# A change to a kernel

A Trainium2 kernel in Tile. Each change is traced through the code before it is run; then its result is given, and at the end why.

## The inputs

From the reference program:

~~~python
kernel_name = 'mk_cond_seq_d2_seqx_r4_2eda0f'
~~~

The reference program's inputs, by name, type and shape:

~~~text
x: float32 [128, 64, 256]
itok_B_0_2: int32 [128]
itok_B_0_15: int32 [128]
L0_cond_w1_nr: float32 [256, 256]
L0_cond_b1_nr: float32 [256]
L0_cond_w2_nr: float32 [256, 256]
L0_cond_b2_nr: float32 [256]
L0_cond_w1_tsr: float32 [256, 256]
L0_cond_b1_tsr: float32 [256]
L0_cond_w2_tsr: float32 [256, 256]
L0_cond_b2_tsr: float32 [256]
L0_cond_w1_sr: float32 [256, 512]
L0_cond_b1_sr: float32 [512]
L0_cond_w2_sr: float32 [512, 256]
L0_cond_b2_sr: float32 [256]
L0_cond_w3_sr: float32 [256, 256]
L0_cond_b3_sr: float32 [256]
L0_cond_gamma: float32 [256]
L0_cond_beta: float32 [256]
L1_cond_down_W: float32 [64, 256]
L1_cond_down_b: float32 [64]
L1_cond_up_W: float32 [256, 64]
L1_cond_up_b: float32 [256]
L1_cond_expert_W: float32 [16, 64, 64]
L1_cond_expert_b: float32 [16, 64]
L1_cond_domain_emb: float32 [16, 64]
L1_cond_ln_gamma: float32 [256]
L1_cond_ln_beta: float32 [256]
~~~

## The kernel

This version passes the check below.

~~~python
from contextlib import ExitStack
import numpy as np
import concourse.bass as bass
import concourse.bacc as bacc
import concourse.tile as tile
from concourse import mybir
from concourse.bass_utils import run_bass_kernel_spmd
F32 = mybir.dt.float32
F16 = mybir.dt.float16
I32 = mybir.dt.int32
U8 = mybir.dt.uint8
AF = mybir.ActivationFunctionType
ALU = mybir.AluOpType
AX = mybir.AxisListType
ET = mybir.EngineType
PSUM = bass.MemoryType.PSUM
P = 128
B, S, H, A, E = 128, 64, 256, 64, 16
SC = 64.0
EPS = 1e-5
NE = E + 2
LEAD = 5
NMAX = {"S": 32, "N": 34, "T": 32}
BASE = {"S": 0, "N": 32, "T": 66}
NT = 98
SLOTS = 4 * NT
FAR = 1000.0
BIG = 8192.0
YD = H + A
AHEAD = 3
LAST = 100
XBYTES = P * 2 * S * 4
UBYTES = P * 2 * H * 2
XMAX = (B - 1) * XBYTES
UMAX = (NE - 1) * UBYTES
class Pack:
    def __init__(self, **parts):
        self.at, n = {}, 0
        for k, a in parts.items():
            self.at[k] = (n, a.shape[1:])
            n += int(np.prod(a.shape[1:]))
        self.array = np.ascontiguousarray(
            np.concatenate([a.reshape(a.shape[0], -1) for a in parts.values()], axis=1)
        )
    def view(self, t, k):
        n, shape = self.at[k]
        v = t[:, n : n + int(np.prod(shape))]
        if len(shape) == 2:
            v = v.rearrange("p (a b) -> p a b", a=shape[0])
        return v
def layout(x, itok_B_0_2, itok_B_0_15, **w):
    f = lambda a: np.ascontiguousarray(np.asarray(a))
    w = {k.replace("L0_cond_", "").replace("L1_cond_", ""): f(v) for k, v in w.items()}
    two = lambda a: f(a.reshape(-1, P, a.shape[1]).transpose(1, 0, 2))
    col = lambda a: f(a.reshape(-1, P).T)
    rep = lambda a, n=P: f(np.broadcast_to(a.reshape(1, -1), (n, a.size)))
    r = np.arange(P, dtype=np.float32)
    packs = {
        "ids": Pack(cls=f(itok_B_0_2).reshape(B, 1), dom=f(itok_B_0_15).reshape(B, 1)),
        "pc": Pack(tri=(r[:, None] < r[None, :]).astype(np.float32), bid=r[:, None],
                   ident=np.eye(P, dtype=np.float32)),
        "pd": Pack(dwT=two(w["down_W"].T), gamc=col(w["gamma"]), betc=col(w["beta"]),
                   dwb=np.tile(w["down_b"], 2).reshape(P, 1), b1s=col(w["b1_sr"]), b2s=col(w["b2_sr"]),
                   b1n=col(w["b1_nr"]), b1t=col(w["b1_tsr"]), bos=col(w["b3_sr"]), bon=col(w["b2_nr"]),
                   bot=col(w["b2_tsr"])),
        "w1s": Pack(w=two(w["w1_sr"])),
        "wos": Pack(wo=two(w["w3_sr"]), woT=two(w["w3_sr"].T)),
        "w2s": Pack(w=two(w["w2_sr"])),
        "wn": Pack(w1=two(w["w1_nr"]), wo=two(w["w2_nr"]), woT=two(w["w2_nr"].T)),
        "wt": Pack(w1=two(w["w1_tsr"]), wo=two(w["w2_tsr"]), woT=two(w["w2_tsr"].T)),
        "rows": Pack(gam=rep(w["gamma"], 1), lng=rep(w["ln_gamma"], 1), lnb=rep(w["ln_beta"], 1)),
        "brow": Pack(n=rep(w["b2_nr"], 1), t=rep(w["b2_tsr"], 1), upb=rep(w["up_b"], 1), beta=rep(w["beta"], 1)),
        "ex": Pack(w=f(np.concatenate([w["expert_W"]] * 2, axis=1).transpose(1, 0, 2))),
        "eb": Pack(b=f(w["expert_b"].T), emb=f(w["domain_emb"].T)),
        "upT": Pack(w=f(np.concatenate([w["up_W"].T, w["up_W"].T], axis=0))),
    }
    arrays = {"xT": f(f(x).reshape(B, S, 2, P).transpose(0, 3, 2, 1)).reshape(B, P, 2 * S)}
    arrays.update({k: p.array for k, p in packs.items()})
    return arrays, packs
class Builder:
    def __init__(self, tc, nc, d, packs, out):
        self.tc, self.nc, self.d, self.packs, self.out = tc, nc, d, packs, out
    def sb(self, name, shape, dt=F32):
        return self.sp.tile(shape, dt, name=name)
    def load(self, name, eng=None, dt=F32, rows=None):
        src = self.d[name]
        n = rows or src.shape[0]
        t = self.sb("i_" + name, [n, src.shape[1]], dt)
        (eng or self.nc.sync).dma_start(t, src.to_broadcast([n, src.shape[1]]) if rows else src)
        pack = self.packs[name]
        return {k: pack.view(t, k) for k in pack.at}
    def build(self):
        tc = self.tc
        with ExitStack() as es:
            es.enter_context(tc.manual_schedule())
            self.sp = es.enter_context(tc.tile_pool(name="sp", bufs=1))
            self.pp = es.enter_context(tc.tile_pool(name="pp", bufs=1, space=PSUM))
            self.y = [self.pp.tile([P, 2, 512], F32, name=f"y{i}") for i in range(2)]
            self.hid = [self.pp.tile([P, 512], F32, name=f"hid{i}") for i in range(2)]
            self.pdTb = self.pp.tile([P, 4, P], F32, name="pdT")
            self.pdT = self.pdTb[:, 0]
            self.pup = self.pp.tile([P, 2, H], F32, name="pup")
            dp = es.enter_context(tc.tile_pool(name="dp", bufs=1, space=bass.MemoryType.DRAM))
            self.utd = dp.tile([NE, P, 2 * H], F16, name="utd")
            self.buffers()
            self.prologue()
            self.cascade()
    def buffers(self):
        t2 = lambda n, s, dt=F32: [self.sb(f"{n}{i}", s, dt) for i in range(2)]
        self.xr = [self.sb(f"xr{i}", [P, 4, 2 * S]) for i in range(AHEAD + 1)]
        self.xfirst = {(c, p): self.sb(f"xf{c}{p}", [P, 4, 2 * S]) for c in "NT" for p in range(AHEAD)}
        self.xh1, self.xl1 = t2("xh", [P, 2, 258], F16), t2("xl", [P, 2, 258], F16)
        self.xh, self.xl = ([t[:, :, 0:256] for t in ts] for ts in (self.xh1, self.xl1))
        self.g, self.gh, self.gl = t2("g", [P, 2, 256]), t2("gh", [P, 2, 256], F16), t2("gl", [P, 2, 256], F16)
        self.s1g = self.sb("s1g", [P, 4, 256])
        self.s1h, self.s1l = self.sb("s1h", [P, 4, 256], F16), self.sb("s1l", [P, 4, 256], F16)
        self.st = t2("st", [P, 12])
        self.v, self.rs, self.nm1 = t2("v", [P, 4]), t2("rs", [P, 4]), t2("nm1", [P, 2])
        self.ds = t2("ds", [P, 2, A])
        self.zt = t2("zt", [P, 2, H])
        self.hg, self.t1, self.t2 = t2("hg", [P, P]), t2("t1", [P, 2, P], F16), t2("t2", [P, 2, P], F16)
        self.u = t2("u", [P, 4, 2 * H], F16)
        self.y2, self.o = t2("y2", [P, 2, H]), t2("o", [P, 2, H])
        self.idx = {c: self.sb("idx" + c, [P, LEAD], I32) for c in "SNT"}
        self.lu = {c: self.sb("lu" + c, [1, 4], I32) for c in "SNT"}
        self.lf = self.sb("lf", [P, 1], F16)
    def split(self, src, hi, lo, scale=SC, dve=False):
        nc = self.nc
        if dve:
            nc.vector.tensor_scalar(hi, src, scale, None, ALU.mult)
        else:
            nc.scalar.activation(hi, src, AF.Copy, scale=scale)
        nc.vector.scalar_tensor_tensor(lo, src, scale, hi, ALU.mult, ALU.subtract)
    def split_pool(self, src, wide, hi, lo):
        nc = self.nc
        nc.scalar.activation(wide, src, AF.Copy, scale=SC)
        nc.scalar.activation(hi, src, AF.Copy, scale=SC)
        nc.gpsimd.tensor_tensor(lo, wide, hi, ALU.subtract)
    def prologue(self):
        nc, sb = self.nc, self.sb
        V = nc.vector
        ids = self.load("ids", dt=I32)
        pc = self.load("pc", eng=nc.scalar)
        exw = self.load("ex")["w"]
        upT = self.upT = self.load("upT", eng=nc.scalar)["w"]
        pd = self.pd = self.load("pd", eng=nc.scalar)
        w1s = self.load("w1s", eng=nc.scalar)["w"]
        w2s = self.load("w2s", eng=nc.scalar)["w"]
        self.ident, self.bid, self.tri = pc["ident"], pc["bid"], pc["tri"]
        rowS = sb("rowS", [P, 128])
        nc.gpsimd.iota(rowS, [[1, 128]], base=-int(FAR), channel_multiplier=0, allow_small_or_imprecise_dtypes=True)
        self.mhalf = sb("mhalf", [P, 4])
        nc.gpsimd.memset(self.mhalf, -0.5)
        warm = sb("warm", [P, 4])
        nc.scalar.activation(warm, self.mhalf, AF.Gelu)
        self.ut = sb("ut", [P, NE, 2 * H], F16)
        nc.gpsimd.memset(self.ut[A:P, :, H : 2 * H], 0.0)
        row = sb("row", [P, SLOTS])
        nc.gpsimd.iota(row, [[1, SLOTS]], base=0, channel_multiplier=0, allow_small_or_imprecise_dtypes=True)
        ones = sb("ones", [P, P])
        nc.gpsimd.memset(ones, 1.0)
        avg = sb("avg", [P, P])
        nc.gpsimd.memset(avg, 1.0 / H)
        base = sb("base", [P, 4])
        nc.gpsimd.memset(base[:, 0:1], 0.0)
        nc.gpsimd.memset(base[:, 1:2], 4.0 * BASE["N"])
        nc.gpsimd.memset(base[:, 2:3], 4.0 * BASE["T"])
        for i in range(2):
            nc.gpsimd.memset(self.t1[i][A:P], 1.0)
        self.W = {}
        for c in "NT":
            self.W[c + "b"] = sb("bias" + c, [P, YD], F16)
            nc.gpsimd.memset(self.W[c + "b"], 0.0)
        self.one16 = sb("one16", [P, P], F16)
        nc.gpsimd.memset(self.one16, 1.0)
        m = sb("m", [P, 4])
        V.tensor_scalar(m[:, 0:1], ids["cls"], 2, None, ALU.is_equal)
        bid16 = sb("bid16", [P, 1], F16)
        V.tensor_copy(bid16, self.bid)
        pr, pr2 = self.hid
        nc.tensor.matmul(pr[:, 0:1], self.tri, m[:, 0:1], start=True, stop=True)
        dS = sb("dS", [P, 1])
        V.scalar_tensor_tensor(dS, m[:, 0:1], -FAR, pr[:, 0:1], ALU.mult, ALU.add)
        oh = sb("oh", [P, SLOTS], F16)
        V.tensor_scalar(oh[:, 0:128], rowS, dS, None, ALU.is_equal)
        nc.tensor.matmul(pr2[0:1, 0:128], bid16, oh[:, 0:128], start=True, stop=True)
        self.tx = sb("tx", [1, 128], I32)
        V.tensor_scalar(self.tx, pr2[0:1, 0:128], float(XBYTES), None, ALU.mult)
        for p in range(AHEAD):
            self.fetch_x("S", p, self.values(self.tx[:, 4 * p : 4 * p + 4], XMAX))
            if p == 0:
                self.late_wos = self.load("wos")
        self.eb = self.load("eb")
        self.brow = self.load("brow", rows=33)
        rk, ms = sb("rk", [P, 8]), sb("ms", [P, 1])
        ti, ti2 = sb("ti", [P, 4], I32), sb("ti2", [P, 4], I32)
        tf = self.tf = sb("tf", [P, 4])
        cnt = sb("cnt", [P, 3])
        cnti = self.cnti = sb("cnti", [P, 6], I32)
        dest, ev = sb("dest", [P, 1]), sb("ev", [P, 4])
        ev16 = sb("ev16", [P, 1], F16)
        dg = sb("dg", [P, 2, A])
        dgc = self.dgc = sb("dgc", [P, 2, A])
        pdt = self.pdT
        b32 = sb("b32", [P, P], F16)
        self.idh, self.idl = sb("idh", [P, 2, P + A], F16), sb("idl", [P, 2, A], F16)
        def ranks():
            nc.tensor.matmul(pr[:, 0:4], self.tri, m, start=True, stop=True)
            nc.tensor.matmul(pr[:, 4:8], ones, m, start=True, stop=True)
        def average():
            for k in range(2):
                nc.tensor.matmul(pdt[:, 0:A], avg, dg[:, k], start=(k == 0), stop=(k == 1))
        ts, tt = V.tensor_scalar, V.tensor_tensor
        steps = [
            lambda: ts(m[:, 1:2], ids["cls"], 0, None, ALU.is_equal),
            lambda: ts(m[:, 2:3], ids["cls"], 1, None, ALU.is_equal),
            lambda: ts(ev[:, 0:1], ids["dom"], -1.0, float(E), ALU.max, ALU.min),
            lambda: V.tensor_reduce(ms, m[:, 0:3], AX.X, ALU.add),
            lambda: ts(ev[:, 1:2], ev[:, 0:1], -1.0, E + 1.0, ALU.is_equal, ALU.mult),
            lambda: ts(m[:, 3:4], ms, -1.0, 1.0, ALU.mult, ALU.add),
            ranks,
            lambda: ts(ev[:, 2:3], ev[:, 0:1], float(E), None, ALU.is_equal),
            lambda: ts(b32, self.bid.to_broadcast([P, P]), 32.0, -BIG, ALU.mult, ALU.add),
            lambda: tt(ev[:, 3:4], ev[:, 1:2], ev[:, 2:3], ALU.add),
            lambda: V.tensor_copy(rk, pr[:, 0:8]),
            lambda: tt(ev16, ev[:, 3:4], ev[:, 0:1], ALU.add),
            lambda: ts(ti, rk[:, 4:8], 3.0, None, ALU.add),
            lambda: tt(base[:, 0:3], base[:, 0:3], rk[:, 0:3], ALU.add),
            lambda: ts(ti2, ti, 2, None, ALU.arith_shift_right),
        ]
        steps2 = [
            lambda: V.tensor_copy(tf, ti2),
            lambda: ts(dg[:, 0], pd["dwT"][:, 0], pd["gamc"][:, 0:1], None, ALU.mult),
            lambda: ts(base[:, 3:4], tf[:, 1:2], 4.0, 4.0 * BASE["N"], ALU.mult, ALU.add),
            lambda: (ts(dg[:, 1], pd["dwT"][:, 1], pd["gamc"][:, 1:2], None, ALU.mult), average()),
            lambda: tt(base[:, 3:4], base[:, 3:4], rk[:, 3:4], ALU.add),
            lambda: V.tensor_copy(cnt, tf[:, 0:3]),
            lambda: tt(base, base, m, ALU.mult),
            lambda: tt(cnt[:, 1:2], tf[:, 1:2], tf[:, 3:4], ALU.add),
            lambda: V.tensor_reduce(dest, base, AX.X, ALU.add),
            lambda: ts(cnti[:, 0:3], cnt, float(LEAD), None, ALU.max),
            lambda: ts(oh, row, dest, None, ALU.is_equal),
            lambda: ts(cnti[:, 3:6], cnti[:, 0:3], 1, None, ALU.bitwise_and),
        ]
        for f in steps:
            f()
        ew = self.ew = sb("ew", [P, E, A], F16)
        nc.scalar.activation(ew, exw, AF.Copy, scale=SC)
        V.scalar_tensor_tensor(ew[A:P], exw[A:P], SC, ew[A:P], ALU.mult, ALU.subtract)
        self.uh, self.ul = sb("uh", [P, H], F16), sb("ul", [P, H], F16)
        self.split(upT, self.uh, self.ul)
        w1h, w1l = sb("w1sh", [P, 2, 2 * H], F16), sb("w1sl", [P, 2, 2 * H], F16)
        for k in range(2):
            self.split(w1s[:, k], w1h[:, k], w1l[:, k])
        self.W["S1"] = (w1h, w1l)
        self.b1 = sb("b1", [P, 4])
        bh, bl = self.xh1[0][:, :, 256], self.xl1[0][:, :, 256]
        V.tensor_copy(bh, pd["bos"])
        tt(bl, pd["bos"], bh, ALU.subtract)
        w2h, w2l = sb("w2sh", [P, 4, H], F16), sb("w2sl", [P, 4, H], F16)
        wide = sb("wide", [P, 4, H])
        self.expert_products(range(0, 3))
        for i in range(2):
            sl = slice(2 * i, 2 * i + 2)
            self.split_pool(w2s[:, sl], wide[:, sl], w2h[:, sl], w2l[:, sl])
            if i == 0:
                self.xsplit("S", 0)
        self.W["S2"] = (w2h, w2l)
        for f in steps2:
            f()
        nc.gpsimd.tensor_scalar(self.idh[:, 0, 0:P], self.ident, SC, None, ALU.mult)
        nc.gpsimd.tensor_scalar(self.idh[:, 1, A : A + P], self.ident, SC, None, ALU.mult)
        self.expert_splits(0)
        for k in range(2):
            tt(dgc[:, k], dg[:, k], pdt[:, 0:A], ALU.subtract)
        self.dest_ready = (row, oh, ev16, b32, bid16)
        self.expert_splits(1)
    def tables(self):
        nc, sb, V = self.nc, self.sb, self.nc.vector
        row, oh, ev16, b32, bid16 = self.dest_ready
        p1, p2 = self.pup.rearrange("p a b -> p (a b)"), self.pdTb.rearrange("p a b -> p (a b)")[:, 0:SLOTS]
        nc.tensor.matmul(p2[0:1], bid16, oh, start=True, stop=True)
        nc.tensor.matmul(p1[0:1, 0:SLOTS], ev16, oh, start=True, stop=True)
        self.tab = sb("tab", [1, NT + 1, 8], I32)
        nc.gpsimd.memset(self.tab[:, NT - AHEAD :, 0:4], 0)
        nc.gpsimd.memset(self.tab[:, 0, 4:8], 0)
        for o, ps, bytes_ in (
            (self.tab[:, 0 : NT - AHEAD, 0:4], p2[0:1, 4 * AHEAD :], XBYTES),
            (self.tab[:, 1:, 4:8], p1[0:1, 0:SLOTS], UBYTES),
        ):
            V.tensor_scalar(o, ps.rearrange("o (t j) -> o t j", j=4), float(bytes_), None, ALU.mult)
    def store_rows(self):
        nc, sb, V = self.nc, self.sb, self.nc.vector
        p1 = self.pdTb.rearrange("p a b -> p (a b)")
        r = sb("r32", [P, 1])
        for j in range(4):
            nc.gpsimd.iota(r[32 * j : 32 * j + 32], [[0, 1]], base=int(BIG), channel_multiplier=1,
                           allow_small_or_imprecise_dtypes=True)
        self.sidx = sb("sidx", [P, NT], I32)
        for j in range(4):
            s = slice(32 * j, 32 * j + 32)
            V.tensor_scalar(self.sidx[s], p1[s, 0:SLOTS].rearrange("p (t j) -> p t j", j=4)[:, :, j], r[s], None, ALU.add)
    def prep(self, c, w):
        self.split_first(c, w["w1"])
        self.out_products(c, w["woT"])
        self.out_weights(c, w["wo"])
    def out_products(self, c, woT):
        nc = self.nc
        pup = self.pup.rearrange("p a b -> p (a b)")
        for m in range(2):
            for k in range(2):
                nc.tensor.matmul(
                    pup[:, m * A : (m + 1) * A], woT[:, k, m * P : (m + 1) * P], self.dgc[:, k],
                    start=(k == 0), stop=(k == 1),
                )
        if c != "s":
            for k in range(2):
                nc.tensor.matmul(
                    pup[0:33, P : P + A], self.pd["bo" + c][:, k : k + 1].to_broadcast([P, 33]), self.dgc[:, k],
                    start=(k == 0), stop=(k == 1),
                )
    def out_weights(self, c, wo):
        sb, V = self.sb, self.nc.vector
        pup = self.pup.rearrange("p a b -> p (a b)")
        wd, br = sb(f"wd{c}", [P, 2, A]), sb(f"br{c}", [33, YD])
        V.tensor_copy(wd, pup[:, 0 : 2 * A].rearrange("p (m a) -> p m a", m=2))
        if c != "s":
            V.tensor_copy(br[:, P : P + A], pup[0:33, P : P + A])
        h, l = sb(f"wo{c}h", [P, 2, YD], F16), sb(f"wo{c}l", [P, 2, YD], F16)
        for s, o in ((slice(0, P), slice(0, P)), (slice(P, H), slice(P + A, YD))):
            self.split(wo[:, :, s], h[:, :, o], l[:, :, o], dve=True)
        self.split(wd, h[:, :, P : P + A], l[:, :, P : P + A], dve=True)
        self.W[c.upper() + "o"] = (h, l)
        if c == "s":
            return
        for s, o in ((slice(0, P), slice(0, P)), (slice(P, H), slice(P + A, YD))):
            V.tensor_copy(br[:, o], self.brow[c][:, s])
        bh, bl = sb(f"bh{c}", [33, YD], F16), sb(f"bl{c}", [33, YD], F16)
        self.split(br, bh, bl, dve=True)
        bias = self.W[c.upper() + "b"]
        V.tensor_copy(bias[0:1], bh[0:1])
        V.tensor_copy(bias[32:33], bl[32:33])
    def split_first(self, c, w):
        h, l = self.sb(f"w1{c}h", [P, 2, H], F16), self.sb(f"w1{c}l", [P, 2, H], F16)
        self.split(w, h, l)
        self.W[c.upper() + "1"] = (h, l)
    def factors(self):
        nc, V, row = self.nc, self.nc.vector, self.dest_ready[0]
        nn = NMAX["N"]
        nf = self.sb("nf", [P, nn])
        V.tensor_scalar(nf, row[:, 0:nn], self.tf[:, 1:2], None, ALU.is_lt)
        self.bn, self.nf16 = self.sb("bn", [P, 2, nn]), self.sb("nf16", [P, nn], F16)
        for k in range(2):
            V.tensor_scalar(self.bn[:, k], nf, self.pd["b1n"][:, k : k + 1], None, ALU.mult)
        V.tensor_copy(self.nf16, nf)
        self.sn = self.sb("sn", [P, nn])
        V.tensor_scalar(self.sn, nf, 1.0 / SC, None, ALU.mult)
    def expert_ps(self, i):
        t, b = ((0, 0), (1, 0), (0, 1), (1, 1), (0, 0), (1, 0), (1, 1), (1, 0))[i]
        return self.y[t][:, b].rearrange("p (e f) -> p e f", e=2)
    def expert_products(self, todo):
        nc, ew = self.nc, self.ew
        for i in todo:
            for j in range(2):
                w = ew[:, 2 * i + j]
                o = self.expert_ps(i)[:, j]
                for h in (0, A):
                    nc.tensor.matmul(o[h : h + A], w, self.uh, start=True, stop=False, tile_position=(0, h))
                for h in (0, A):
                    nc.tensor.matmul(o[h : h + A], w[0:A], self.ul[0:A], start=False, stop=True, tile_position=(0, h))
    def expert_splits(self, i):
        nc, ut = self.nc, self.ut
        s = slice(2 * i, 2 * i + 2)
        if i < E // 2:
            src, scale = self.expert_ps(i), 1.0 / SC
        else:
            src, scale = self.upT.unsqueeze(1).to_broadcast([P, 2, H]), SC
        nc.scalar.activation(ut[:, s, 0:H], src, AF.Copy, scale=scale)
        nc.vector.scalar_tensor_tensor(
            ut[0:A, s, H : 2 * H], src[0:A], scale, ut[0:A, s, 0:H], ALU.mult, ALU.subtract)
    def bias_operands(self):
        sb, V = self.sb, self.nc.vector
        self.bt, self.ub, self.dw2 = sb("bt", [A, NE]), sb("ub", [NE, H]), sb("dw2", [P, 2, 2, A])
        exb, emb = self.eb["b"], self.eb["emb"]
        V.tensor_tensor(self.bt[:, 0:E], exb, emb, ALU.add)
        V.tensor_copy(self.bt[:, E : E + 1], emb[:, 0:1])
        V.tensor_copy(self.bt[:, E + 1 : NE], emb[:, E - 1 : E])
        V.tensor_tensor(self.ub, self.brow["upb"][0:NE], self.brow["beta"][0:NE], ALU.add)
        for j in range(2):
            V.tensor_copy(self.dw2[:, :, j], self.pd["dwT"])
    def bias_products(self):
        nc = self.nc
        row, oh, ev16, b32, bid16 = self.dest_ready
        nc.tensor.matmul(self.pdTb.rearrange("p a b -> p (a b)")[:, 0:SLOTS], b32, oh, start=True, stop=True)
        nc.tensor.matmul(self.pup[0:NE, 0], self.bt, self.upT[0:A], start=True, stop=True)
        for k in range(2):
            nc.tensor.matmul(
                self.pup[:, 1, 0:1], self.dw2[:, k].rearrange("p a b -> p (a b)"), self.pd["betc"][:, k : k + 1],
                start=(k == 0), stop=(k == 1),
            )
    def biases(self):
        nc, sb, V, ut = self.nc, self.sb, self.nc.vector, self.ut
        self.db, bb = sb("db", [P, 1]), sb("bb", [NE, H])
        bbh, bbl = sb("bbh", [NE, H], F16), sb("bbl", [NE, H], F16)
        V.tensor_tensor(bb, self.pup[0:NE, 0], self.ub, ALU.add)
        V.tensor_tensor(self.db, self.pup[:, 1, 0:1], self.pd["dwb"], ALU.add)
        self.split(bb, bbh, bbl, dve=True)
        self.bb = bbh, bbl
    def read_counts(self):
        _, v = self.nc.values_load_multi_w_load_instructions(
            self.cnti[0:1, 0:6], min_val=0, max_val=max(NMAX.values()),
            skip_runtime_bounds_check_because="tile counts of at most 34",
        )
        self.counts = {
            c: self.nc.s_assert_within(n, LEAD, NMAX[c], skip_runtime_bounds_check_because="at least LEAD, see above")
            for c, n in zip("SNT", v[0:3])
        }
        self.odd = dict(zip("SNT", v[3:6]))
    def values(self, ap, hi, eng=ET.SP):
        _, v = self.nc.values_load_multi_w_load_instructions(
            ap, engines=[eng], min_val=0, max_val=hi,
            skip_runtime_bounds_check_because="batch numbers and expert rows worked out above",
        )
        return v
    def xbuf(self, c, p):
        return self.xfirst.get((c, p), self.xr[p % (AHEAD + 1)])
    def fetch_x(self, c, p, v):
        dst = self.xbuf(c, p)
        for j, n in enumerate(v):
            self.copy_from(dst[:, j], self.d["xT"], n, XBYTES)
    def copy_from(self, dst, src, start, size):
        src = src.rearrange("a p f -> (a p f)").bitcast(U8)[bass.ds(start, size)]
        self.nc.sync.dma_start(dst.bitcast(U8), src.rearrange("(p f) -> p f", p=P))
    def fetch_first(self, c, p):
        self.fetch_x(c, p, self.values(self.tab[:, BASE[c] + p - AHEAD, 0:4], XMAX))
    def fetch(self, c, p):
        v = self.values(self.tab[:, BASE[c] + p], XMAX)
        if p + AHEAD < NMAX[c]:
            self.fetch_x(c, p + AHEAD, v[0:4])
        return v[4:8]
    def fetch_u(self, c, p, v):
        for j in reversed(range(4)):
            e = self.nc.s_assert_within(v[j], 0, UMAX, skip_runtime_bounds_check_because="rows worked out above")
            dst = self.u[p % 2][:, j]
            if c == "S" and p < 2:
                self.nc.sync.dma_start(dst, self.ut[:, bass.ds(e // UBYTES, 1)].rearrange("p o f -> p (o f)"))
            else:
                self.copy_from(dst, self.utd, e, UBYTES)
    def xsplit(self, c, p):
        if p >= NMAX[c]:
            return
        nc = self.nc
        src = self.xbuf(c, p).rearrange("p j (k t) -> p k j t", k=2)
        h = self.xh[p % 2].rearrange("p k (j t) -> p k j t", j=4)
        l = self.xl[p % 2].rearrange("p k (j t) -> p k j t", j=4)
        if c == "S":
            for k in range(2):
                b = self.pd["bos"][:, k : k + 1]
                nc.scalar.activation(h[:, k], src[:, k], AF.Identity, bias=b)
                nc.vector.scalar_tensor_tensor(l[:, k], src[:, k], b, h[:, k], ALU.add, ALU.subtract)
        else:
            nc.scalar.activation(h, src, AF.Copy)
            nc.gpsimd.tensor_tensor(l, src, h, ALU.subtract)
    def mm3(self, out, w, m, rhs, nk):
        nc = self.nc
        (wh, wl), (rh, rl) = w, rhs
        order = [(a, rh, k) for k in range(nk) for a in (wh, wl)] + [(wh, rl, k) for k in range(nk)]
        for n, (a, b, k) in enumerate(order):
            nc.tensor.matmul(out, a[:, k, m * P : (m + 1) * P], b[:, k], start=(n == 0), stop=(n == 3 * nk - 1))
    def L1(self, c, p):
        nc = self.nc
        new = (c, p) == ("S", 0)
        x = (self.xh1[0], self.xl1[0]) if new else (self.xh[p % 2], self.xl[p % 2])
        for m in range(4 if c == "S" else 2):
            ps = self.hid[m % 2]
            if new:
                self.mm3(ps[:, 0:257], self.W["S1"], m, [t[:, :, 0:257] for t in x], 2)
                nc.vector.scalar_tensor_tensor(
                    self.b1[:, m : m + 1], ps[:, 256:257], -1.0 / SC, self.pd["b1s"][:, m : m + 1], ALU.mult, ALU.add)
            else:
                self.mm3(ps[:, 0:256], self.W[c + "1"], m, x, 2)
            ps = ps[:, 0:256]
            if c == "S":
                nc.scalar.activation(self.s1g[:, m], ps, AF.Gelu, bias=self.b1[:, m : m + 1], scale=1.0 / SC)
                if m % 2:
                    self.hl(*(t[:, m - 1 : m + 1] for t in (self.s1g, self.s1h, self.s1l)))
            elif c == "T":
                nc.scalar.activation(self.g[p % 2][:, m], ps, AF.Gelu, bias=self.pd["b1t"][:, m : m + 1], scale=1.0 / SC)
            else:
                nc.scalar.activation(
                    self.g[p % 2][:, m], ps, AF.Gelu, bias=self.bn[:, m, p : p + 1], scale=self.sn[:, p : p + 1])
    def hl(self, g, h, l):
        self.nc.scalar.activation(h, g, AF.Copy)
        self.nc.gpsimd.tensor_tensor(l, g, h, ALU.subtract)
    def ghi(self, p):
        self.nc.scalar.activation(self.gh[p % 2], self.g[p % 2], AF.Copy)
    def glo(self, p):
        self.nc.gpsimd.tensor_tensor(self.gl[p % 2], self.g[p % 2], self.gh[p % 2], ALU.subtract)
    def L2(self, p):
        nc = self.nc
        for m in range(2):
            ps = self.hid[m % 2][:, 0:256]
            self.mm3(ps, self.W["S2"], m, (self.s1h, self.s1l), 4)
            nc.scalar.activation(self.g[p % 2][:, m], ps, AF.Gelu, bias=self.pd["b2s"][:, m : m + 1], scale=1.0 / SC)
        self.ghi(p)
        self.glo(p)
    def X(self, c, p):
        nc = self.nc
        xh, xl = self.xh[p % 2], self.xl[p % 2]
        for par in range(2):
            y = self.y[p % 2][:, par]
            mm = lambda s, a, k, b, start=False: nc.tensor.matmul(
                y[:, s], a[:, k, par::2], b, start=start, stop=False)
            mid = slice(P, P + A)
            if c == "S":
                mm(slice(0, P + A), xh, 0, self.idh[:, 0], start=True)
                mm(slice(P + A, YD), xh, 1, self.idh[:, 1, A:])
                mm(mid, xh, 1, self.idh[:, 1, 0:A])
            else:
                f = self.one16
                if c == "N":
                    f = (self.lf if p >= LAST else self.nf16[:, p : p + 1]).to_broadcast([P, P])
                nc.tensor.matmul(y[:, 0:YD], f, self.W[c + "b"], start=True, stop=False)
                mm(slice(0, P + A), xh, 0, self.idh[:, 0])
                mm(slice(P, YD), xh, 1, self.idh[:, 1])
            for k in range(2):
                mm(mid, xh, k, self.idl[:, k])
            mm(slice(0, P + A), xl, 0, self.idh[:, 0])
            mm(slice(P, YD), xl, 1, self.idh[:, 1])
    def G(self, c, p):
        nc = self.nc
        wh, wl = self.W[c + "o"]
        gh, gl = self.gh[p % 2], self.gl[p % 2]
        for par in range(2):
            y = self.y[p % 2][:, par, 0:YD]
            order = [(gh, b, k) for k in range(2) for b in (wh, wl)] + [(gl, wh, k) for k in range(2)]
            for n, (a, b, k) in enumerate(order):
                nc.tensor.matmul(y, a[:, k, par::2], b[:, k], start=False, stop=(n == 5))
    def yv(self, p):
        y = self.y[p % 2][:, :, 0 : 2 * (P + A)].rearrange("p e (s c) -> p e s c", s=2)
        return y[:, :, :, 0:P]
    def stats1(self, p):
        V = self.nc.vector
        V.bn_stats(self.st[p % 2][:, 0:6], self.yv(p).rearrange("p e s c -> p s c e"))
    def var(self, back, fin):
        a, b = 0 if back else 2, 4 if fin else 2
        p = (back or fin)[1] % 2
        self.nc.vector.tensor_scalar(
            self.v[p][:, a:b], self.st[p][:, 2 + 3 * a : 3 * b : 3], 1.0 / H, SC * SC * EPS, ALU.mult, ALU.add)
    def pow(self, back, fin):
        a, b = 0 if back else 2, 4 if fin else 2
        p = (back or fin)[1] % 2
        self.nc.gpsimd.tensor_tensor(self.rs[p][:, a:b], self.v[p][:, a:b], self.mhalf[:, a:b], ALU.pow)
    def nmean1(self, p):
        self.nc.vector.scalar_tensor_tensor(
            self.nm1[p % 2], self.st[p % 2][:, 1:6:3], -1.0, self.rs[p % 2][:, 0:2], ALU.mult, ALU.mult)
    def dscale(self, p):
        for par in range(2):
            self.nc.scalar.activation(
                self.ds[p % 2][:, par], self.y[p % 2][:, par, P : P + A], AF.Copy, scale=self.rs[p % 2][:, par : par + 1],
            )
    def norm1(self, p):
        for par in range(2):
            self.nc.scalar.activation(
                self.zt[p % 2][:, par].rearrange("p (s c) -> p s c", s=2), self.yv(p)[:, par], AF.Identity,
                bias=self.nm1[p % 2][:, par : par + 1], scale=self.rs[p % 2][:, par : par + 1],
            )
    def dT(self, p):
        for par in range(2):
            self.nc.tensor.matmul(
                self.pdT[par * A : (par + 1) * A], self.ds[p % 2][:, par], self.ident, start=True, stop=True,
                tile_position=(0, par * A),
            )
    def dgelu(self, p):
        nc, t1, t2, g = self.nc, self.t1[p % 2], self.t2[p % 2], self.hg[p % 2]
        nc.scalar.activation(g, self.pdT, AF.Gelu, bias=self.db)
        for par, own in enumerate((slice(0, A), slice(A, P))):
            nc.scalar.activation(t2[own, par], g[own], AF.Copy)
        for par, own in enumerate((slice(0, A), slice(A, P))):
            nc.scalar.activation(t1[0:A, par], g[own], AF.Copy)
    def dlo(self, p):
        V, t2, g = self.nc.vector, self.t2[p % 2], self.hg[p % 2]
        for par, (own, other) in enumerate(((slice(0, A), slice(A, P)), (slice(A, P), slice(0, A)))):
            V.tensor_tensor(t2[other, par], g[own], t2[own, par], ALU.subtract)
    def up(self, p):
        nc = self.nc
        t1, t2, u = self.t1[p % 2], self.t2[p % 2], self.u[p % 2]
        for par in range(2):
            for n in range(2):
                for j in range(4):
                    s = slice(32 * j, 32 * j + 32)
                    o = self.pup[s, par]
                    if n == 0:
                        nc.tensor.matmul(o, t2[:, par, s], u[:, j, 0:H], start=True, stop=False, tile_position=(0, 32 * j))
                    else:
                        nc.tensor.matmul(
                            o, t1[0 : A + 2, par, s], u[0 : A + 2, j, H : 2 * H], start=False, stop=True,
                            tile_position=(0, 32 * j),
                        )
    def scaled(self, p):
        z = self.zt[p % 2]
        self.nc.vector.tensor_tensor(z, z, self.gam.unsqueeze(1).to_broadcast([P, 2, H]), ALU.mult)
    def second(self, p):
        self.nc.vector.tensor_tensor(self.y2[p % 2], self.zt[p % 2], self.pup, ALU.add)
    def stats2(self, p):
        V = self.nc.vector
        V.bn_stats(self.st[p % 2][:, 6:12], self.y2[p % 2].rearrange("p e c -> p c e"))
    def centred2(self, p):
        V, y2, st = self.nc.vector, self.y2[p % 2], self.st[p % 2]
        for par in range(2):
            V.scalar_tensor_tensor(
                y2[:, par], y2[:, par], st[:, 7 + 3 * par : 8 + 3 * par], self.lng, ALU.subtract, ALU.mult)
    def norm2(self, p):
        V, o, y2 = self.nc.vector, self.o[p % 2], self.y2[p % 2]
        for par in range(2):
            V.scalar_tensor_tensor(
                o[:, par], y2[:, par], self.rs[p % 2][:, 2 + par : 3 + par], self.lnb, ALU.mult, ALU.add)
    def store(self, c, p):
        if p >= LAST:
            k = self.tail.index(p)
            idx = self.idx[c][:, k : k + 1]
        else:
            idx = self.sidx[:, BASE[c] + p : BASE[c] + p + 1]
        inst = self.nc.gpsimd.indirect_dma_start(
            out=self.out.rearrange("b (r e) f -> (b r) (e f)", e=2),
            out_offset=bass.IndirectOffsetOnAxis(ap=idx, axis=0),
            in_=self.o[p % 2].rearrange("p e f -> p (e f)"), in_offset=None,
            bounds_check=B * 32 - 1, oob_is_err=False,
        )
        self.tc.declare_no_dep(inst.ins, group="stores", reason="each store is for batches of its own")
        self.tc.add_to_no_dep_group("stores", inst.ins)
    STEADY_S = "stats2 stats1 var dgelu pow store L2 early X dlo scaled L1 dscale centred2 nmean1 up second norm2 norm1 G dT xsplit"
    STEADY = "stats2 stats1 var dgelu pow store L1 X dlo scaled ghi xsplit dscale centred2 nmean1 up second norm2 norm1 glo G dT"
    FIRST_S = "stats2 stats1 var leave dgelu X x0 pow L2 dlo scaled dscale centred2 nmean1 up second norm2 norm1 dT L1 G ghi glo store xsplit"
    FIRST = "dgelu stats2 stats1 var leave pow X x0 G dlo scaled dscale centred2 nmean1 up second norm2 norm1 L1 ghi store glo dT xsplit"
    GAP = "stats2 stats1 var dgelu pow xsplit L1 dlo scaled dscale ghi centred2 nmean1 up second norm2 norm1 glo store dT"
    TAIL = "dgelu stats2 stats1 var leave pow X store G dlo scaled dscale centred2 nmean1 up second norm2 norm1 dT"
    BY_CLASS = "L1 early X G store xsplit x0".split()
    def body(self, tiles, order, at={}, x0=None, nxt=None):
        cur, prev, back, last, fin, out = tiles
        v = None
        crossing = prev and not (cur and cur[0] == prev[0])
        if cur and not crossing and cur not in (("S", 0), ("S", 1)):
            v = self.fetch(*cur)
        parts = {
            "stats2": (self.stats2, fin), "stats1": (self.stats1, back), "dgelu": (self.dgelu, last),
            "store": (self.store, out), "L2": (self.L2, prev), "X": (self.X, prev), "dlo": (self.dlo, last),
            "scaled": (self.scaled, last), "L1": (self.L1, cur), "early": (self.L1, cur), "ghi": (self.ghi, cur), "glo": (self.glo, cur),
            "dscale": (self.dscale, back), "centred2": (self.centred2, fin), "nmean1": (self.nmean1, back),
            "up": (self.up, last), "second": (self.second, last), "norm2": (self.norm2, fin),
            "norm1": (self.norm1, back), "G": (self.G, prev), "dT": (self.dT, back),
            "x0": (self.xsplit, x0), "xsplit": (self.xsplit, nxt),
        }
        for name in order.split():
            if name == "leave":
                if prev and prev[1] == self.tail[-1]:
                    self.leave2(prev[0])
            elif name in ("var", "pow"):
                if back or fin:
                    getattr(self, name)(back, fin)
            else:
                f, t = parts[name]
                if t:
                    f(*t) if name in self.BY_CLASS else f(t[1])
            if name in at:
                v = at[name]() or v
        if "fetch" in at:
            at["fetch"]()
        if crossing:
            self.fetch_u(*prev, self.values(self.lu[prev[0]], UMAX))
            if cur:
                self.fetch(*cur)
        elif prev:
            self.fetch_u(*prev, v)
        if "end" in at:
            at["end"]()
    def steady(self, c, p, at={}):
        t = [(c, p - i) if p >= i else None for i in range(6)]
        early = c == "S" and p in (1, 2)
        order = self.STEADY_S if c == "S" else self.STEADY
        order = order.replace(" L1" if early else " early", "")
        self.body(t, order, at, nxt=(c, p + 1))
    def cascade(self):
        tc, nc = self.tc, self.nc
        before = None
        for c in "SNT":
            if before is None:
                self.opening()
            else:
                self.turn(before, c)
            with ExitStack() as es:
                for p in range(LEAD, NMAX[c]):
                    es.enter_context(tc.If(self.counts[c] > p))
                    self.steady(c, p)
            before = c
        self.turn(before, None)
    def opening(self):
        nc = self.nc
        first = lambda c, p: lambda: self.fetch_first(c, p)
        def splits(*todo):
            for i in todo:
                self.expert_splits(i)
        def zero_mid():
            self.out_products("s", self.late_wos["woT"])
            self.expert_products(range(3, 6))
            for k, s in ((0, slice(P, P + A)), (1, slice(0, A))):
                self.split(self.dgc[:, k], self.idh[:, k, s], self.idl[:, k], dve=True)
        def zero_split():
            splits(2, 3)
            self.out_weights("s", self.late_wos["wo"])
        def zero_end():
            splits(4)
            self.bias_operands()
            self.tables()
            self.fetch("S", 0)
            return self.fetch("S", 1)
        def one_early():
            splits(5)
        def one_mid():
            self.expert_products(range(6, 8))
            self.bias_products()
        def loads():
            self.wn, self.wt = self.load("wn"), self.load("wt")
            rows = self.load("rows", rows=P)
            self.gam, self.lng, self.lnb = rows["gam"], rows["lng"], rows["lnb"]
            for i in range(2):
                nc.sync.dma_start(self.ut[A + i : A + i + 1, :, H : 2 * H], self.bb[i])
        def keep():
            nc.gpsimd.dma_start(self.utd.rearrange("e p f -> p e f"), self.ut)
            for p in range(AHEAD):
                self.fetch_first("N", p)
        def one():
            splits(6, 7, 8)
            self.biases()
            self.store_rows()
        def two():
            self.prep("n", self.wn)
            self.factors()
            nc.gpsimd.tensor_scalar(self.gam, self.gam, SC, None, ALU.mult)
        def three():
            self.prep("t", self.wt)
            self.read_counts()
        s = lambda p: ("S", p) if p >= 0 else None
        plan = (
            {"L1": zero_mid, "xsplit": zero_split},
            {"L2": zero_end, "early": one_early, "G": one_mid, "xsplit": one, "fetch": loads},
            {"xsplit": two, "end": keep},
            {"xsplit": three},
            {},
        )
        for p, at in enumerate(plan):
            self.steady("S", p, at)
    def turn(self, a, c):
        with self.tc.If(self.odd[a] == 1) as odd:
            self.change(a, c, LAST + 4, 1)
        with odd.Else():
            self.change(a, c, LAST + 5, 0)
    def change(self, a, c, L, gap):
        self.leave(a, L)
        tile = lambda q: (c, q) if q >= 0 else (a, L + 1 + q)
        if not c:
            for p in range(LEAD):
                t = [(a, L + 1 + p - i) if 1 + p <= i else None for i in range(6)]
                self.body(t, self.TAIL)
            return
        for p in range(-gap, LEAD):
            if p < 0 or (p == 0 and not gap):
                t = [None if gap else (c, 0)] + [(a, L + 1 - i) for i in range(1, 6)]
                self.body(t, self.FIRST_S if a == "S" else self.FIRST, x0=(c, 0), nxt=(c, 1) if not gap else None)
            elif p == 0:
                t = [(c, 0), None] + [(a, L + 1 - i) for i in range(1, 5)]
                self.body(t, self.GAP, nxt=(c, 1))
            else:
                t = [(c, p - i) if i <= p else (a, L + 1 + p - i + gap) if p - i + gap < 0 else None for i in range(6)]
                self.body(t, self.STEADY, nxt=(c, p + 1))
            if c == "N" and 0 <= p < AHEAD:
                self.fetch_first("T", p)
    def leave(self, a, L):
        n = self.counts[a]
        self.tail = [L - i for i in reversed(range(LEAD))]
        if a == "N":
            self.nc.vector.tensor_copy(self.lf, self.nf16[:, bass.ds(n - 1, 1)])
    def leave2(self, a):
        n = self.counts[a]
        self.nc.vector.tensor_copy(self.lu[a], self.tab[:, bass.ds(n + BASE[a], 1), 4:8].rearrange("o t j -> o (t j)"))
        self.nc.vector.tensor_copy(self.idx[a], self.sidx[:, bass.ds(n + (BASE[a] - LEAD), LEAD)])
def kernel(**inputs):
    arrays, packs = layout(**inputs)
    nc = bacc.Bacc("TRN2", target_bir_lowering=False, num_devices=1)
    d = {
        k: nc.dram_tensor(f"in_{k}", a.shape, mybir.dt.from_np(a.dtype), kind="ExternalInput").ap()
        for k, a in arrays.items()
    }
    out = nc.dram_tensor("out_0_dram", (B, S, H), F32, kind="ExternalOutput").ap()
    with tile.TileContext(nc) as tc:
        Builder(tc, nc, d, packs, out).build()
    r = run_bass_kernel_spmd(nc, [{f"in_{k}": a for k, a in arrays.items()}], core_ids=[0])
    return r.results[0]["out_0_dram"]
~~~

## The check

Each version is built for the chip and then run in the instruction-level simulator with its race detector on. The run must end, and the outputs must be finite and agree with the reference within bounds. A version can fail by a data race, a semaphore race, a deadlock, NaN or inf, wrong values, a read of memory that it has not written, or a refusal by the build. The simulator fills memory that was never written with NaN and refuses most reads of bytes that still belong to an earlier tile. Tile gives a tile its slot at its first write; tiles of one tag take their slots in the order in which the code first writes them, while other ready work may be reordered; a deadlock over slots is found when the kernel is built.

## Change 1, to the kernel above

~~~diff
--- before.py
+++ after.py
@@ -679,6 +679,8 @@
         early = c == "S" and p in (1, 2)
         order = self.STEADY_S if c == "S" else self.STEADY
         order = order.replace(" L1" if early else " early", "")
+        if c == "S" and p >= 4:
+            order = order.replace(" xsplit", "").replace("L1 dscale", "L1 xsplit dscale")
         self.body(t, order, at, nxt=(c, p + 1))
     def cascade(self):
         tc, nc = self.tc, self.nc
~~~

### Trace

1. The only hunk is in `steady`. For `c == "S" and p >= 4` it takes `xsplit` off the end of the order string and places it between `L1` and `dscale`. The buffers involved are `xh[(p+1)%2]` and `xl[(p+1)%2]` (written) and `xbuf("S", p+1)` (read). No pool tag, shape, PSUM bank or new operand is involved.

2. Do the string edits match? `STEADY_S` contains "X dlo scaled L1 dscale centred2". `early` is true only for p in (1, 2), so at p >= 4 `order.replace(" early", "")` runs first and leaves "L2 X dlo scaled L1 dscale". Removing " xsplit" hits the single one at the end, after "dT". "L1 dscale" occurs once and becomes "L1 xsplit dscale". `body` therefore still calls `xsplit` exactly once per tile, so it is not lost.

3. Do any hooks hang on the moved name? `if name in at:` would fire a hook earlier. The plan uses "xsplit" for p = 0, 1, 2 and 3 (`zero_split`, `one`, `two`, `three`); its entry for p = 4 is `{}`. Tiles from LEAD = 5 pass no `at`. No preparation work moves, and `read_counts` in `three` still runs in tile 3.

4. Does the early write destroy operands still needed? At p = 4, `nxt` is ("S", 5), so `h = self.xh[p % 2]` inside `xsplit` is `xh[1]`, with `xl[1]`. Their last readers are those of tile 3: `L1` in body 3, and `X(prev)` in body 4, with `xh, xl = self.xh[p % 2], self.xl[p % 2]` at prev = 3. In the new order `X` stands before `L1`, hence before `xsplit`. The write after read is traced in the right direction, and Tile emits the wait of ACT and DVE on the PE reads.

5. Does `L1` of the current tile read the buffers being written? At p = 4 it takes `xh[0]`, `xl[0]`; the `new` branch with column 256 applies only to ("S", 0). At p = 5 the roles swap: X(4) and the write use index 0, while L1(5) uses index 1. At p = 31 `nxt` is 32, and `if p >= NMAX[c]: return` leaves `xsplit` empty.

6. Is the source present? Tile p+1 is fetched in body p-2 by `self.fetch_x(c, p + AHEAD, v[0:4])`: tile 5 in body 2, into `xr[1]`. That fetch is traced at the head of body 2, well before body 4. Body 4 fetches tile 7 into `xr[3]`, a different slot from `xr[1]`. The later overwrite of `xr[1]` is tile 9, in body 6, after the read in body 4. The DMA-to-ACT and DMA-to-DVE dependencies are ordinary tracked ones.

7. Could the in-order queues now block in a cycle? On ACT, the split waits for PE's X reads and for the x DMA. X is issued on PE before L1, and the ACT Gelu calls of L1 that precede the split already wait on later matmuls. The Trainium skill's tensor engine page states that MATMULs complete in program order, so X is finished by then. On DVE, `l` waits on the ACT `h`, which waits on nothing later on DVE. On SP, x for tile 5 stands ahead of body 2's own `fetch_u`. Every edge points backwards in trace order, so no cycle forms.

8. Are engine rules affected? The DVE instruction has `src`, the `[P, 1]` bias and `h` all starting at partition 0, so no quadrant mismatch arises. New neighbours on ACT are the L1 copies and `dscale`; on DVE, `scaled` and `centred2`. None touches `xh`, `xl` or `xr`. `hl` on GpSimd reads `s1g` and `s1h` only.

9. What of leaving the class with n tiles? With n = 5, body 4 splits nonexistent tile 5 into `xh[1]`, as it did before, from data fetched in body 2. `turn` sees odd and uses L = 104, so X in FIRST_S reads `xh[0]`, tile 4. With n = 6, body 5 writes index 0 and L = 105 reads index 1. The following `x0` split of ("N", 0) writes index 0 after `X` in that order. Nothing valid is lost.

10. No fault was found. The riskiest access is the early overwrite of `xh`/`xl` of tile p-1; it is closed by "L2 X dlo scaled L1 xsplit", where X comes first and the current tile uses the other parity. Values are unchanged, and only timing shifts. The forecast is a pass.

Verdict before the run: it passes the check (chance of passing: 96 in 100).

### Result

The version passed the check.

## Why change 1 passed

A near version read memory that it had not written, or went out of bounds:

~~~text
RuntimeError: Attempt to read data for psum tensor pup_68 (id: 6) accessed memory that's partially uninitialized
~~~

From that version to this one:

~~~diff
--- before.py
+++ after.py
@@ -630,5 +630,5 @@
         self.tc.declare_no_dep(inst.ins, group="stores", reason="each store is for batches of its own")
         self.tc.add_to_no_dep_group("stores", inst.ins)
-    STEADY_S = "stats2 stats1 var dgelu pow store L2 early X dlo scaled L1 xsplit dscale centred2 nmean1 up second norm2 norm1 G dT"
+    STEADY_S = "stats2 stats1 var dgelu pow store L2 early X dlo scaled L1 dscale centred2 nmean1 up second norm2 norm1 G dT xsplit"
     STEADY = "stats2 stats1 var dgelu pow store L1 X dlo scaled ghi xsplit dscale centred2 nmean1 up second norm2 norm1 glo G dT"
     FIRST_S = "stats2 stats1 var leave dgelu X x0 pow L2 dlo scaled dscale centred2 nmean1 up second norm2 norm1 dT L1 G ghi glo store xsplit"
@@ -680,4 +680,6 @@
         order = self.STEADY_S if c == "S" else self.STEADY
         order = order.replace(" L1" if early else " early", "")
+        if c == "S" and p >= 4:
+            order = order.replace(" xsplit", "").replace("L1 dscale", "L1 xsplit dscale")
         self.body(t, order, at, nxt=(c, p + 1))
     def cascade(self):
~~~

The weak point is that `xsplit` is also a hook point: `body` runs `at[name]()` straight after the named part. Tile 1's plan holds `"G": one_mid` and `"xsplit": one`. `one_mid` calls `bias_products`, whose matmuls write `self.pup[0:NE, 0]` and `self.pup[:, 1, 0:1]`. `one` calls `biases`, which reads both.

The near version moved `xsplit` inside `STEADY_S` itself, so in tile 1 it stood before `G`, and `biases` was traced before its producer. Until then `pup` had been written only by `out_products` (columns 0 to 127) and by `tables` (one partition, 392 columns). `V.tensor_tensor(bb, self.pup[0:NE, 0], self.ub, ALU.add)` needs 18 partitions by 256 columns. That fits "partially uninitialized" on `pup_68`; the message does not name the instruction, so this read is the likely one.

Here `if c == "S" and p >= 4` keeps tiles 0 to 3 on the old order, and the plan for tile 4 is `{}`. The rule comes from the code: a hook's position in the order string is its position in the trace, and a tracked dependency cannot supply a producer traced later.

The moved split itself is safe because `X` of tile p-1 precedes it and `L1` of tile p uses the other parity.

The trace in hindsight. Step 3 decided it: the plan uses "xsplit" for p = 0 to 3, its entry for p = 4 is empty, so no hook moves. Recounting the buffers in steps 4 to 6 and 9 gives the same indices: tile 5 in `xr[1]`, fetched in body 2; tile 7 in `xr[3]`; tile 9 back in `xr[1]` in body 6. Step 10 ranks the `xh`/`xl` overwrite as riskiest, while the near version broke at the hook order that step 3 closes. The pass settles the doubts about parity and cycles for this run in the simulator, on the paths that it took; behaviour on the chip was not run.

To carry over. When a named part moves within an order string that also triggers hooks, list every tile whose plan hangs work on that name and check that each hook's producer hooks still come earlier; a guard on the tile number that starts past the last such tile moves no hook.
